# A change to a kernel

A Trainium2 kernel in raw Bass. Each change is traced through the code before it is run; then its result is given, and at the end why.

## The inputs

The reference program's inputs, by name, type and shape:

~~~text
x: float32 [3125, 128]
src: int32 [53125]
dst: int32 [53125]
edge_type_64: int32 [53125]
L0_gnn_W_self: float32 [128, 128]
L0_gnn_b_self: float32 [128]
L0_gnn_W_msg: float32 [128, 128]
L0_gnn_b_msg: float32 [128]
L0_gnn_rel_emb: float32 [64, 128]
L1_gnn_W1_l: float32 [128, 128]
L1_gnn_W1_r: float32 [128, 128]
L1_gnn_b1: float32 [128]
L1_gnn_W2_l: float32 [128, 128]
L1_gnn_W2_r: float32 [128, 128]
L1_gnn_b2: float32 [128]
~~~

## The kernel

This version passes the check below. Parts that the changes do not touch are left out, as marked.

~~~python
from contextlib import ExitStack
import math
import numpy as np
import concourse.bass as bass
from concourse import mybir
ALU = mybir.AluOpType
ACT = mybir.ActivationFunctionType
AX = mybir.AxisListType
F32 = mybir.dt.float32
F16 = mybir.dt.float16
I32 = mybir.dt.int32
P = 128
N = 3125
D = 128
E = 53125
RELATIONS = 64
REL_ROW = P - RELATIONS
GROUP = 4
PAIR = 2
PAIRS = GROUP // PAIR
TILES = 416
GROUPS = TILES // GROUP
FULL_TILES = E // P
REST = E - FULL_TILES * P
SLOTS = 2
RING = 2
BLOCKS = (N + P - 1) // P
TILE_W = 12
GROUP_W = 38
MOST_SHIFT = GROUP_W - TILE_W
HALVES = (slice(0, 13), slice(13, BLOCKS))
TILE_C = BLOCKS * TILE_W
TYPE_W = 19
TYPE_COL = (0, 5, 12, 19)
REL_C = (BLOCKS - 1 - HALVES[1].start) * GROUP_W
WIDTH = N + GROUP_W + 1
CHUNK = 512
CHUNKS = (N + CHUNK - 1) // CHUNK
LAST = N - CHUNK * (CHUNKS - 1)
SUB = CHUNK // P
ALL_CHUNKS = 3 * CHUNKS
SPLIT = 2048.0
SCALE = 256.0
LOADED = 2
NEXT = 4
LOW_AT, TYPE_AT, M_AT, WIN_AT = 0, P, 2 * P, 2 * P + TILE_C
HOT_C = WIN_AT + TYPE_W
LOW, TYPE, PLACED, OFFSET, FROM_BASE = range(5)
PART = 256
MARGIN = 22
EARLY_PARTS = 11
PACE = 8
READY = [math.ceil((PART * (h + 1) + MARGIN) * E / (N * P * GROUP)) for h in range(EARLY_PARTS)]
EARLY = EARLY_PARTS // 2
POSTED = EARLY - 1
DONE = [READY[2 * k + 1] + PACE for k in range(EARLY)]
X_PIECES = 5
X_PIECE = BLOCKS // X_PIECES
MOST_EDGES = 2048.0
MOST_VALUE = 60000.0
PEAKS = 10 + CHUNKS
EPS = 1e-5
NO_NODE = 4096
assert TYPE_COL[-1] + TYPE_W <= GROUP_W and GROUPS % (2 * NEXT) == 0
assert WIDTH % 2 == 0 and 13 * GROUP_W <= 512 and LAST <= P and CHUNKS == 7
assert N - (BLOCKS - 1) * P <= REL_ROW and X_PIECE * X_PIECES == BLOCKS
assert all(READY[h] + PACE < READY[h + 1] + 1 for h in range(EARLY_PARTS - 1))
assert READY[-1] + PACE < GROUPS and GROUPS % (4 * LOADED) == 0
def layer_of(q):
    return q // CHUNKS
def chunk_of(q):
    return q % CHUNKS
def nodes_of(q):
    return CHUNK if chunk_of(q) < CHUNKS - 1 else LAST
def tiles_of(q):
    return SUB if chunk_of(q) < CHUNKS - 1 else 1
def slot_of(q):
    return q % 2 if q >= EARLY else 0
def before(q):
    return q - 1 if q < EARLY else -1 if q == EARLY else q - 2
def summed_before(q):
    return q - 1 if q <= EARLY else -1 if q == EARLY + 1 else q - 2
def stored_in(slot):
    return 16 * ((CHUNKS + 1 - slot) // 2)
def normalised(q):
    return q if layer_of(q) == 0 else q - CHUNKS
def gnn_program(nc, x, src_t, dst_t, type_t, first_dst, rel_emb, w_msg, w_self, w1_l, w1_r,
                w2_l, w2_r, b_self, b_msg, b1, b2, x1_dram, h_dram, out):
    with ExitStack() as ctx:
        def sb(name, shape, dtype=F32):
            return ctx.enter_context(nc.sbuf_tensor(name, shape, dtype))
        def sem(name):
            return ctx.enter_context(nc.semaphore(name))
        A = sb("counts", [P, BLOCKS, WIDTH], F16)
        table0 = sb("table0", [P, BLOCKS, 2, D], F16)
        table1 = sb("table1", [P, BLOCKS, 2, D], F16)
        hot = sb("hot", [P, SLOTS, PAIRS, HOT_C, PAIR], F16)
        iota = sb("iota", [P, TILE_C, PAIR], F16)
        iota_type = sb("iota_type", [P, PAIRS, TYPE_W, PAIR], F16)
        edge = sb("edges", [P, 5, TILES], F16)
        next_node = sb("next_node", [P, GROUPS], F16)
        next_block = sb("next_block", [P, GROUPS], F16)
        next_hot = sb("next_hot", [P, 2, BLOCKS, NEXT], F16)
        base_i = sb("base", [P, GROUPS], I32)
        place_i = sb("place", [P, GROUPS, GROUP - 1], I32)
# ... lines 106 to 116 left out
        stats = sb("stats", [P, SUB, 6])
        moments = sb("moments", [P, SUB, 2])
        std = sb("std", [P, SUB])
        eps_col = sb("eps_col", [P, 1])
        peaks = sb("peaks", [P, PEAKS])
        limits = sb("limits", [P, PEAKS])
        over = sb("over", [P, PEAKS])
# ... lines 124 to 127 left out
            "p (b d) -> p b d", d=D)
        whole = A[:].rearrange("p b w -> p (b w)")
        lists = whole.bitcast(I32).rearrange("p (b w) -> p b w", b=BLOCKS)
        src_i, dst_i, type_i, block_i, first_i, start_i = (
            lists[:, block, WIDTH // 2 - TILES:WIDTH // 2] for block in range(6))
        later = hot[:].rearrange("p s h c t -> p (s h c t)").bitcast(F32)
        weights_later = later[:, 0:4 * D].rearrange("p (k d) -> p k d", d=D)
        sum_second = later[:, 4 * D:4 * D + CHUNK]
        new_second = later[:, 4 * D + CHUNK:4 * D + 2 * CHUNK]
        checks = later[:, 4 * D + 2 * CHUNK:4 * D + 2 * CHUNK + TILES]
        steps = later[:, 4 * D + 2 * CHUNK + TILES:4 * D + 2 * CHUNK + TILES + GROUPS]
        assert 4 * D + 2 * CHUNK + TILES + GROUPS <= SLOTS * HOT_C * GROUP // 2
        ident = new_first[:, 0:P]
        bias_in = scaled_flat[0:33].rearrange("p (k d) -> p k d", k=4)
        bias_rest = own_T[32:33, 0:3 * D].rearrange("p (k d) -> p k d", k=3)
        def by_tile(buffer):
            return buffer.rearrange("p (g t) -> p g t", t=GROUP)
        def sum_T(q):
            return (sum_first[:], sum_second)[slot_of(q)]
        def new(q):
            return (new_first[:], new_second)[slot_of(q)].rearrange("p (t d) -> p t d", d=D)
        scaled = scaled_flat[:].rearrange("p (t d) -> p t d", d=D)
        def rows(buffer, q):
            return buffer[0:LAST, 0, :] if tiles_of(q) == 1 else buffer
        def weight(layer, which):
# ... lines 153 to 156 left out
        def table_out(q):
            return (table1, table0)[layer_of(q)]
        def table_rows(table, q, part):
            first = chunk_of(q) * SUB
            if tiles_of(q) == 1:
                return table[0:LAST, first, part, :]
            return table[:, first:first + SUB, part, :]
        ps = ctx.enter_context(nc.psum_tensor("ps", [P, 8, 512], F32))
        DEG = 7
# ... lines 166 to 192 left out
        prep = sem("prep")
# ... lines 194 to 196 left out
        x_lo = sem("x_lo")
# ... lines 198 to 201 left out
        released = sem("released")
# ... lines 203 to 215 left out
        sigmoid_done = sem("sigmoid_done")
        ln_step = sem("ln_step")
        std_ready = sem("std_ready")
        rows_ready = sem("rows_ready")
        hi_ready = sem("hi_ready")
        lo_ready = sem("lo_ready")
        rows_stored = [sem(f"rows_stored{k}") for k in range(2)]
        check_step = sem("check_step")
# ... lines 224 to 226 left out
        flag_ready = sem("flag_ready")
        def wait_copied(eng, groups):
            for half in range(2):
                eng.wait_ge(copied[half], groups)
        free_words = whole.bitcast(F32)
        def placed(at, count, dtype=F32):
            piece = free_words[:, at:at + count]
            return (piece if dtype == F32 else piece.bitcast(dtype)), at + count
        g_iota, at = placed(0, N)
        g_hot, at = placed(at, N)
        g_mean_T, at = placed(at, N)
        g_rdeg, at = placed(at, N)
        g_rows_of_bias, at = placed(at, N)
        g_bias_rows = g_rows_of_bias[0:33]
        g_src, at = placed(at, TILES, I32)
        g_dst, at = placed(at, TILES, I32)
        g_type, at = placed(at, TILES, I32)
        g_dst_f, at = placed(at, TILES)
        g_index, at = placed(at, 2, I32)
        g_ones, at = placed(at, P)
        g_source, at = placed(at, D)
        g_relation, at = placed(at, D)
        g_own, at = placed(at, D)
        g_residual, at = placed(at, D)
        g_own_T, at = placed(at, P)
        g_mean_tile, at = placed(at, P)
        g_bias_tile, at = placed(at, P)
        g_sigmoid, at = placed(at, D)
        g_new, at = placed(at, D)
        g_stats, at = placed(at, 6)
        g_moments, at = placed(at, 2)
        g_std, at = placed(at, 1)
        g_flat, at = placed(at, 6 * D)
        g_weights = g_flat.rearrange("p (k d) -> p k d", k=6)
        g_flat, at = placed(at, 3 * D)
        g_bias_all = g_flat
        g_bias = g_flat[0:33].rearrange("p (k d) -> p k d", k=3)
        g_ident, at = placed(at, P)
        G_DENSE = slice(P, P + D)
        G_LOADS = 16 * (3 + 6 + 4)
# ... lines 267 to 420 left out
                    def dense(tile, size, layer=k - 1):
                        q = layer * BLOCKS + tile
                        hold(pe, gs_own, q * 32 + 32)
                        nc.tensor.transpose(ps[:, 7, 0:size], g_own[0:size],
                                            g_ident[0:size, 0:size]).then_inc(gs_turned, 1)
                        hold(pe, gs_own_T, q + 1)
                        to = ps[0:size, 7, G_DENSE]
                        keep = 33 if layer == 0 else 1
                        nc.tensor.matmul(to, g_mean_tile[:, 0:size],
                                         g_weights[:, 2 * layer, :], start=True, stop=False)
                        nc.tensor.matmul(to, g_own_T[:, 0:size], g_weights[:, 2 * layer + 1, :],
                                         start=False, stop=False)
                        nc.tensor.matmul(to, g_bias_tile[0:keep, 0:size],
                                         g_bias[0:keep, layer, :],
                                         start=False, stop=True).then_inc(gs_dense, 1)
# ... lines 436 to 495 left out
        block = ctx.enter_context(nc.Block())
# ... lines 497 to 531 left out
        def _(pool):
# ... lines 533 to 551 left out
            nc.gpsimd.memset(bias_sel[32:33, :], 1.0 / SPLIT).then_inc(constants, 1)
            nc.gpsimd.memset(rel_ones[REL_ROW:P, :], 1.0).then_inc(constants, 1)
            general_gpsimd(pool)
        @block.scalar
        def _(act):
            act.dma_start(first_i, first_dst.partition_broadcast(P)).then_inc(dst_in, 16)
            act.dma_start(type_i, type_t).then_inc(type_in, 16)
            def x_piece(piece):
                span = slice(piece * X_PIECE, (piece + 1) * X_PIECE)
                act.wait_ge(x_in[0], 16)
                if (piece + 1) * X_PIECE > BLOCKS // 2:
                    act.wait_ge(x_in[1], 48)
                nc.scalar.activation(table0[:, span, 0, :], stage_x[:, span], ACT.Copy,
                                     scale=SCALE).then_inc(x_hi, 1)
            def lead(q):
                nodes = nodes_of(q)
                act.wait_ge(agg_done, q + 1)
                if before(q) >= 0:
                    act.wait_ge(messages_done, before(q) + 1)
                if q == EARLY:
                    wait_copied(act, GROUPS)
                nc.scalar.activation(sum_T(q)[:, 0:nodes], ps[:, sums_bank(q), 0:nodes],
                                     ACT.Copy, scale=1.0 / SCALE).then_inc(sum_ready, 1)
            def turn_out(q):
                nodes = nodes_of(q)
                act.wait_ge(turned, q + 1)
                if q:
                    act.wait_ge(dense_done, q)
                else:
                    act.wait_ge(weights_ready, 3)
                nc.scalar.copy(own_T[:, 0:nodes], ps[:, turn_bank(q), 0:nodes]
                               ).then_inc(own_ready, 1)
            def scale(q):
                part = min(P, nodes_of(q))
                act.wait_ge(messages_done, q + 1)
                act.wait_ge(rdeg_ready, min(q, CHUNKS - 1) + 1)
                if q and layer_of(q - 1) == 1:
                    act.wait_ge(rows_ready, q)
                elif q:
                    act.wait_ge(y_ready, q)
                else:
                    act.wait_ge(weights_ready, 3)
                for t in range(tiles_of(q)):
                    tile = chunk_of(q) * SUB + t
                    last = nc.scalar.activation(
                        scaled[0:part, t], ps[0:part, messages_bank(q), t * D:(t + 1) * D],
                        ACT.Copy, scale=rdeg[0:part, tile:tile + 1])
                last.then_inc(messages_scaled, 1)
            def root(q):
                part = min(P, nodes_of(q))
                act.wait_ge(ln_step, 3 * normalised(q) + 2)
                if q:
                    act.wait_ge(rows_ready, q)
                nc.scalar.activation(std[0:part, 0:tiles_of(q)],
                                     moments[0:part, 0:tiles_of(q), 1],
                                     ACT.Sqrt, bias=eps_col[0:part]).then_inc(std_ready, 1)
            def gate(q):
                act.wait_ge(y_ready, q + 1)
                nc.scalar.activation(rows(scaled, q), rows(new(q), q), ACT.Sigmoid
                                     ).then_inc(sigmoid_done, 1)
            def high(q):
                act.wait_ge(rows_ready, q + 1)
                nc.scalar.activation(table_rows(table_out(q), q, 0), rows(new(q), q), ACT.Copy,
                                     scale=SCALE).then_inc(hi_ready, 1)
            act.wait_ge(base_ready, 1)
            for group in range(GROUPS):
# ... lines 618 to 628 left out
                if group < X_PIECES:
                    x_piece(group)
                for k in range(EARLY):
                    behind = group - DONE[k]
                    if behind == 1:
                        lead(k)
                    elif behind == 2:
                        turn_out(k)
                    elif behind == 8:
                        scale(k)
                    elif behind == 14:
                        root(k)
                    elif behind == 18:
                        high(k)
            for q in range(EARLY, ALL_CHUNKS):
                opens = chunk_of(q) == 0
# ... lines 645 to 662 left out
        @block.tensor
        def _(pe):
            def row(tile, at, width):
                return hot[:, tile // GROUP % SLOTS, tile % GROUP // PAIR, at:at + width,
                           tile % PAIR]
            def blocks_of(tile, half):
                return row(tile, M_AT, TILE_C).rearrange("p (b w) -> p b w", w=TILE_W)[
                    :, HALVES[half], :]
            def count(group, places):
                at = [slice(0, TILE_W)] + [bass.ds(value, TILE_W) for value in places]
                tiles = [GROUP * group + t for t in range(GROUP)]
                then, ends = group + 1, group == GROUPS - 1
                def blocks(half, t):
                    return nc.tensor.matmul(
                        window(group, half)[:, :, at[t]], row(tiles[t], LOW_AT, P),
# ... lines 678 to 710 left out
            def aggregate(q, blocks, first=0, width=None):
                table, nodes = table_in(q), nodes_of(q)
                width = width or nodes
                at = chunk_of(q) * CHUNK + first
                for b in blocks:
                    if q >= CHUNKS and chunk_of(q) == 0 and b % SUB == 0:
                        pe.wait_ge(lo_ready, (layer_of(q) - 1) * CHUNKS + b // SUB + 1)
                    if b == first == 0 and summed_before(q) >= 0:
                        pe.wait_ge(sum_ready, summed_before(q) + 1)
                    for part in range(2):
                        last = nc.tensor.matmul(
                            ps[:, sums_bank(q), first:first + width], table[:, b, part, :],
                            A[:, b, at:at + width], start=b == part == 0,
                            stop=b + 1 == BLOCKS and part == 1, skip_group_check=True)
                    if b + 1 == BLOCKS and first + width == nodes:
                        last.then_inc(agg_done, 1)
            def turn(q):
                if q:
                    pe.wait_ge(own_ready, q)
                else:
                    pe.wait_ge(weights_ready, 3)
                if q and turn_bank(q) == messages_bank(q - 1):
                    pe.wait_ge(messages_scaled, q)
                for t in range(tiles_of(q)):
                    size = min(P, nodes_of(q))
                    for part in range(2):
                        last = nc.tensor.matmul(
                            ps[:, turn_bank(q), t * P:t * P + size],
                            table_in(q)[:, chunk_of(q) * SUB + t, part, :], ident_h[:, 0:size],
                            start=part == 0, stop=part == 1, skip_group_check=True)
                last.then_inc(turned, 1)
            def count_degrees(q):
                if q:
                    pe.wait_ge(rdeg_ready, q)
                for t in range(tiles_of(q)):
                    size, tile = min(P, nodes_of(q)), q * SUB + t
                    last = nc.tensor.matmul(
                        ps[0:size, DEG, tile:tile + 1],
                        A[:, BLOCKS - 1, tile * P:tile * P + size], rel_ones[:, 0:1],
                        start=True, stop=True)
                last.then_inc(deg_done, 1)
            def dense(q, tiles):
# ... lines 753 to 780 left out
                if t + 1 == tiles_of(q):
                    last.then_inc(dense_done, 1)
            def all_tiles(q):
                return range(tiles_of(q))
            def parts(group):
                for h in range(EARLY_PARTS):
                    since = group - (READY[h] + 1)
                    if 0 <= since < PACE:
                        blocks = range(BLOCKS * since // PACE, BLOCKS * (since + 1) // PACE)
                        return h, blocks
                return None, ()
            pe.wait_ge(cleared, 1)
            pe.wait_ge(place_ready, 1)
            for group in range(GROUPS):
# ... lines 795 to 798 left out
                        skip_runtime_bounds_check_because="they have been clipped")[1]
                mine = group % LOADED * (GROUP - 1)
                count(group, places[mine:mine + GROUP - 1])
                part, blocks = parts(group)
                if part is not None:
                    if 0 in blocks:
                        wait_copied(pe, READY[part])
                        pe.wait_ge(x_lo, X_PIECES)
                    aggregate(part // 2, blocks, part % 2 * PART, PART)
                for k in range(EARLY):
                    behind = group - DONE[k]
                    if behind == 0:
                        turn(k)
                        count_degrees(k)
                    elif 3 <= behind < 3 + SUB:
                        dense(k, [behind - 3])
            wait_copied(pe, GROUPS)
            aggregate(EARLY, range(BLOCKS), PART, PART)
            turn(EARLY)
# ... lines 818 to 839 left out
        def _(dve):
            nc.vector.memset(stage_x[32:REL_ROW, BLOCKS - 1, :], 0.0).then_inc(pads_zero, 1)
            nc.vector.memset(next_node[:, GROUPS - 1:GROUPS], 0.0)
            nc.vector.memset(next_block[:, GROUPS - 1:GROUPS], 0.0)
            for slot in range(SLOTS):
                nc.vector.memset(hot[:, slot, :, TYPE_AT:TYPE_AT + P - RELATIONS, :], 0.0)
            for bank in range(2 * RING):
                last = nc.vector.memset(ps[:, bank, :], 0.0)
            last.then_inc(cleared, 1)
            early = GROUPS - 1
            def of_groups(count=GROUP):
                return base_i[:].unsqueeze(2).to_broadcast([P, GROUPS, count])
            dve.wait_ge(dst_in, 32)
            nc.vector.memset(first_i[:, 0:1], 0).then_inc(prep, 1)
            dve.wait_ge(prep, 1)
            nc.vector.tensor_scalar(base_i[:], by_tile(first_i)[:, :, 0], 0, N - 1, ALU.max,
                                    ALU.min).then_inc(base_ready, 1)
            dve.wait_ge(base_ready, 1)
            nc.vector.scalar_tensor_tensor(by_tile(start_i), of_groups(), float(MOST_SHIFT),
                                           by_tile(first_i), ALU.add, ALU.min).then_inc(prep, 1)
            nc.vector.tensor_tensor(by_tile(edge[:, FROM_BASE, :]), by_tile(dst_i), of_groups(),
                                    ALU.subtract).then_inc(prep, 1)
            dve.wait_ge(prep, 2)
            nc.vector.tensor_tensor(by_tile(start_i), by_tile(start_i), of_groups(), ALU.max
                                    ).then_inc(prep, 1)
            nc.vector.tensor_tensor(next_node[:, 0:early], by_tile(dst_i)[:, 0:early, GROUP - 1],
                                    base_i[:, 1:GROUPS], ALU.is_equal).then_inc(prep, 1)
            dve.wait_ge(prep, 4)
            nc.vector.tensor_tensor(edge[:, OFFSET, :], dst_i, start_i, ALU.subtract
                                    ).then_inc(prep, 1)
            nc.vector.tensor_tensor(place_i[:], by_tile(start_i)[:, :, 1:GROUP],
                                    of_groups(GROUP - 1), ALU.subtract
                                    ).then_inc(place_ready, 1)
            dve.wait_ge(src_in, 16)
            nc.vector.tensor_scalar(block_i, src_i, P.bit_length() - 1, None,
                                    ALU.arith_shift_right).then_inc(prep, 1)
            dve.wait_ge(prep, 7)
            nc.vector.scalar_tensor_tensor(edge[:, PLACED, :], block_i, float(TILE_W),
                                           edge[:, OFFSET, :], ALU.mult, ALU.add
                                           ).then_inc(prep, 1)
            nc.vector.scalar_tensor_tensor(edge[:, LOW, :], block_i, -float(P), src_i,
                                           ALU.mult, ALU.add).then_inc(prep, 1)
            nc.vector.scalar_tensor_tensor(next_block[:, 0:early],
                                           by_tile(block_i)[:, 0:early, GROUP - 1], float(P),
                                           next_node[:, 0:early], ALU.add, ALU.mult
                                           ).then_inc(prep, 1)
            dve.wait_ge(type_in, 16)
            nc.vector.tensor_scalar(edge[:, TYPE, :], type_i, 0, RELATIONS - 1, ALU.max, ALU.min
                                    ).then_inc(prep, 1)
            dve.wait_ge(prep, 11)
            dve.wait_ge(constants, 5)
            def one_hots(group):
                slot = group % SLOTS
                if group >= SLOTS:
                    dve.wait_ge(released, group - SLOTS + 1)
                if group % NEXT == 0:
                    nc.vector.tensor_tensor(
                        next_hot[:, group // NEXT % 2],
                        iota[:, P:P + BLOCKS, 0:1].to_broadcast([P, BLOCKS, NEXT]),
                        next_block[:, group:group + NEXT].unsqueeze(1).to_broadcast(
                            [P, BLOCKS, NEXT]), ALU.is_equal)
                for kind, at, width, numbers in (
                        (LOW, LOW_AT, P, None), (TYPE, TYPE_AT + REL_ROW, RELATIONS, None),
                        (PLACED, M_AT, TILE_C, None), (FROM_BASE, WIN_AT, TYPE_W, iota_type[:])):
                    if numbers is None:
                        numbers = iota[:, 0:width, :].unsqueeze(1).to_broadcast(
                            [P, PAIRS, width, PAIR])
                    last = nc.vector.tensor_tensor(
                        hot[:, slot, :, at:at + width, :], numbers,
                        edge[:, kind, group * GROUP:(group + 1) * GROUP].rearrange(
                            "p (h t) -> p h t", t=PAIR).unsqueeze(2).to_broadcast(
                            [P, PAIRS, width, PAIR]), ALU.is_equal)
                last.then_inc(v_hot, 1)
            def x_piece(piece):
                span = slice(piece * X_PIECE, (piece + 1) * X_PIECE)
                dve.wait_ge(x_hi, piece + 1)
                nc.vector.scalar_tensor_tensor(
                    table0[:, span, 1, :], stage_x[:, span], SCALE, table0[:, span, 0, :],
                    ALU.mult, ALU.subtract).then_inc(x_lo, 1)
            def constant(step):
                if step == 0:
# ... lines 921 to 959 left out
            CONSTANTS = 6
            def degrees(k):
                tiles = slice(k * SUB, k * SUB + tiles_of(k))
                part = min(P, nodes_of(k))
                dve.wait_ge(deg_done, k + 1)
                dve.wait_ge(deg_step, 2 * k + 1)
                nc.vector.tensor_copy(degree[0:part, tiles], ps[0:part, DEG, tiles]
                                      ).then_inc(deg_step, 1)
                dve.wait_ge(deg_step, 2 * k + 2)
                nc.vector.tensor_scalar(rdeg[:, tiles], degree[:, tiles], 1.0, None, ALU.max
                                        ).then_inc(deg_step, 1)
                dve.wait_ge(deg_step, 2 * k + 3)
                nc.vector.reciprocal(rdeg[:, tiles], rdeg[:, tiles]).then_inc(rdeg_ready, 1)
            def add_up(q):
# ... lines 974 to 981 left out
                nc.vector.tensor_tensor(rows(new(q), q), dense_rows(q), rows(scaled, q), ALU.add
                                        ).then_inc(y_ready, 1)
            def measure(q):
                size = min(P, nodes_of(q))
                dve.wait_ge(y_ready, q + 1)
                for t in range(tiles_of(q)):
                    last = nc.vector.bn_stats(stats[0:size, t], new(q)[0:size, t])
                last.then_inc(ln_step, 1)
            def combine(q):
                size = min(P, nodes_of(q))
                dve.wait_ge(ln_step, 3 * normalised(q) + 1)
                if q:
                    dve.wait_ge(rows_ready, q)
                for t in range(tiles_of(q)):
                    last = nc.vector.bn_aggr(moments[0:size, t], stats[0:size, t])
                last.then_inc(ln_step, 1)
            def invert(q):
                n, size = normalised(q), min(P, nodes_of(q))
                dve.wait_ge(std_ready, n + 1)
                nc.vector.reciprocal(std[0:size, 0:tiles_of(q)], std[0:size, 0:tiles_of(q)]
                                     ).then_inc(ln_step, 1)
            def normalise(q, tiles):
                n, size = normalised(q), min(P, nodes_of(q))
                dve.wait_ge(ln_step, 3 * n + 3)
                for t in tiles:
                    last = nc.vector.tensor_scalar(
                        new(q)[0:size, t], new(q)[0:size, t], moments[0:size, t, 0:1],
                        std[0:size, t:t + 1], ALU.subtract, ALU.mult)
                if t + 1 == tiles_of(q):
                    last.then_inc(rows_ready, 1)
            def swish(q):
                dve.wait_ge(sigmoid_done, chunk_of(q) + 1)
                nc.vector.tensor_tensor(rows(new(q), q), rows(new(q), q), rows(scaled, q),
                                        ALU.mult).then_inc(rows_ready, 1)
            def peak(q):
                dve.wait_ge(rows_ready, q + 1)
                size, at = min(P, nodes_of(q)), 10 + chunk_of(q)
                nc.vector.tensor_reduce(peaks[0:size, at:at + 1], new(q)[0:size, 0:tiles_of(q)],
                                        AX.XY, ALU.max, apply_absolute_value=True
                                        ).then_inc(check_step, 1)
            def low(q):
                dve.wait_ge(hi_ready, q + 1)
                dve.wait_ge(rows_ready, q + 1)
                nc.vector.scalar_tensor_tensor(
                    table_rows(table_out(q), q, 1), rows(new(q), q), SCALE,
                    table_rows(table_out(q), q, 0), ALU.mult, ALU.subtract
                ).then_inc(lo_ready, 1)
            def check_edges():
                within = by_tile(checks)
                from_base = by_tile(edge[:, FROM_BASE, :])
                floors = checks[:, 0:GROUPS]
                wait_copied(dve, GROUPS)
                nc.vector.memset(checks[:, FULL_TILES:TILES], 0.0).then_inc(check_step, 1)
                nc.vector.tensor_tensor(steps[:, 0:early], base_i[:, 1:GROUPS],
                                        base_i[:, 0:early], ALU.subtract).then_inc(check_step, 1)
                dve.wait_ge(check_step, 2)
                nc.vector.tensor_scalar(checks[:, 0:FULL_TILES], edge[:, OFFSET, 0:FULL_TILES],
                                        -(TILE_W - 1) / 2, None, ALU.add)
                nc.vector.tensor_scalar(checks[0:REST, FULL_TILES:TILES],
                                        edge[0:REST, OFFSET, FULL_TILES:TILES],
                                        -(TILE_W - 1) / 2, None, ALU.add).then_inc(check_step, 1)
                dve.wait_ge(check_step, 3)
                nc.vector.tensor_reduce(peaks[:, 0:1], checks, AX.X, ALU.max,
                                        apply_absolute_value=True).then_inc(check_step, 1)
# ... lines 1046 to 1051 left out
                nc.vector.tensor_scalar(within[0:REST, early:GROUPS, GROUP - 1],
                                        from_base[0:REST, early:GROUPS, GROUP - 1],
                                        middle, None, ALU.add).then_inc(check_step, 1)
                dve.wait_ge(check_step, 5)
                nc.vector.tensor_reduce(peaks[:, 9:10], checks, AX.X, ALU.max,
# ... lines 1057 to 1089 left out
                nc.vector.tensor_scalar(
                    peaks[:, 6:7], base_i[:, GROUPS - 1:GROUPS], -1.0, float(N - TILE_W),
                    ALU.mult, ALU.add).then_inc(check_step, 1)
                dve.wait_ge(check_step, 17)
                nc.vector.tensor_reduce(peaks[:, 5:6], floors, AX.X, ALU.max
# ... lines 1095 to 1100 left out
            CHECKS = 20
            for group in range(GROUPS):
                one_hots(group)
                if 3 <= group < 3 + X_PIECES:
                    x_piece(group - 3)
                if group == 3 + X_PIECES:
                    dve.wait_ge(x_lo, X_PIECES)
                    nc.vector.memset(table1[REL_ROW:P, BLOCKS - 1], 0.0)
                if 0 <= group - (4 + X_PIECES) < CONSTANTS:
                    constant(group - (4 + X_PIECES))
                for k in range(EARLY):
                    behind = group - DONE[k]
                    if behind == 4:
                        degrees(k)
                    elif behind == 11:
                        add_up(k)
                    elif behind == 12:
                        measure(k)
                    elif behind == 13:
                        combine(k)
                    elif behind == 17:
                        invert(k)
                    elif 18 <= behind < 18 + SUB // 2:
                        normalise(k, range(2 * (behind - 18), 2 * (behind - 17)))
                    elif behind == 22:
                        low(k)
            for q in range(EARLY - 1, ALL_CHUNKS):
                if EARLY <= q < CHUNKS:
                    degrees(q)
                if q == CHUNKS:
# ... lines 1131 to 1161 left out
def kernel(**inputs):
# ... lines 1163 to 1165 left out
    def lay(name, array):
        arrays[name] = np.ascontiguousarray(array)
# ... lines 1168 to 1187 left out
    args = {name: nc.dram_tensor(name, a.shape, mybir.dt.from_np(a.dtype),
                                 kind="ExternalInput").ap() for name, a in arrays.items()}
    for name, shape in (("x1_dram", (N, D)), ("h_dram", (N, D))):
        args[name] = nc.dram_tensor(name, shape, F32, kind="Internal").ap()
    args["out"] = nc.dram_tensor("out", (N, D), F32, kind="ExternalOutput").ap()
# ... lines 1193 to 1195 left out
~~~

## The check

Each version is built for the chip and then run in the instruction-level simulator with its race detector on. The run must end, and the outputs must be finite and agree with the reference within bounds. A version can fail by a data race, a semaphore race, a deadlock, NaN or inf, wrong values, a read of memory that it has not written, or a refusal by the build. The simulator fills memory that was never written with NaN and refuses most reads of bytes that still belong to an earlier tile. The race detector takes semaphore waits and drains, with what follows from them, as order. Queue order serves between TensorE's matmuls and transposes, except in the row-tile case below; on another engine it does not order a compute instruction's write after an earlier compute instruction's read, whatever the distance. It also counts as data races, when nothing orders them, two engines on one PSUM bank and 32-partition quadrant, reads included; two matmuls from different row tiles of one tiling mode into one bank and quadrant; and two Pool instructions in which different Q7 cores both read or both write the same 16 partitions, the cores being counted from each operand's start partition. A wait on an engine's compute instruction covers its earlier compute instructions. Most reads of SBUF or PSUM bytes last written under another tensor's name are refused, padding included.

## Change 1, to the kernel above

~~~diff
--- before.py
+++ after.py
@@ -22,7 +22,7 @@
 GROUPS = TILES // GROUP
 FULL_TILES = E // P
 REST = E - FULL_TILES * P
-SLOTS = 2
+SLOTS = 3
 RING = 2
 BLOCKS = (N + P - 1) // P
 TILE_W = 12
@@ -43,17 +43,44 @@
 SCALE = 256.0
 LOADED = 2
 NEXT = 4
-LOW_AT, TYPE_AT, M_AT, WIN_AT = 0, P, 2 * P, 2 * P + TILE_C
+TYPE_AT, LOW_AT, M_AT, WIN_AT = 0, P, 2 * P, 2 * P + TILE_C
 HOT_C = WIN_AT + TYPE_W
-LOW, TYPE, PLACED, OFFSET, FROM_BASE = range(5)
+PLACED, FROM_BASE = range(2)
+PIECE, PIECES = 64, 3
+assert RELATIONS == PIECE and REL_ROW + PIECES * PIECE == M_AT
+THIRD_SLOT = 12
 PART = 256
 MARGIN = 22
 EARLY_PARTS = 11
-PACE = 8
 READY = [math.ceil((PART * (h + 1) + MARGIN) * E / (N * P * GROUP)) for h in range(EARLY_PARTS)]
 EARLY = EARLY_PARTS // 2
 POSTED = EARLY - 1
-DONE = [READY[2 * k + 1] + PACE for k in range(EARLY)]
+def spread():
+    blocks, done, turns, tiles = [], [0] * EARLY, [0] * EARLY, [[0] * SUB for _ in range(EARLY)]
+    part, block, waiting = 0, 0, []
+    for group in range(GROUPS):
+        room = 4
+        if waiting and waiting[0][0] <= group:
+            k, t = waiting.pop(0)[1:]
+            room = 1
+            if t is None:
+                turns[k] = group
+                waiting = [(group + 2 + t, k, t) for t in range(SUB)]
+            else:
+                tiles[k][t] = group
+        first, count = block, 0
+        if part < EARLY_PARTS and group > READY[part]:
+            count = min(room, BLOCKS - block)
+        blocks.append((part, range(first, first + count)))
+        block += count
+        if block == BLOCKS:
+            if part % 2:
+                done[part // 2] = group
+                waiting.append((group + 1, part // 2, None))
+            part, block = part + 1, 0
+    return blocks, done, turns, tiles, (part, block)
+BEHIND, DONE, TURN, TILE, LEFT = spread()
+LAST_TILE = [groups[-1] for groups in TILE]
 X_PIECES = 5
 X_PIECE = BLOCKS // X_PIECES
 MOST_EDGES = 2048.0
@@ -64,8 +91,9 @@
 assert TYPE_COL[-1] + TYPE_W <= GROUP_W and GROUPS % (2 * NEXT) == 0
 assert WIDTH % 2 == 0 and 13 * GROUP_W <= 512 and LAST <= P and CHUNKS == 7
 assert N - (BLOCKS - 1) * P <= REL_ROW and X_PIECE * X_PIECES == BLOCKS
-assert all(READY[h] + PACE < READY[h + 1] + 1 for h in range(EARLY_PARTS - 1))
-assert READY[-1] + PACE < GROUPS and GROUPS % (4 * LOADED) == 0
+assert GROUPS % (4 * LOADED) == 0 and LEFT[0] == EARLY_PARTS - 1
+assert LAST_TILE[EARLY - 1] + 2 < GROUPS <= LAST_TILE[EARLY - 1] + 6
+assert LAST_TILE[POSTED - 1] + 19 < GROUPS
 def layer_of(q):
     return q // CHUNKS
 def chunk_of(q):
@@ -74,6 +102,10 @@
     return CHUNK if chunk_of(q) < CHUNKS - 1 else LAST
 def tiles_of(q):
     return SUB if chunk_of(q) < CHUNKS - 1 else 1
+def hot_slot(group):
+    return group % 2 if group < THIRD_SLOT else (group - THIRD_SLOT + 2) % SLOTS
+def hot_before(group):
+    return max((g for g in range(group) if hot_slot(g) == hot_slot(group)), default=-1)
 def slot_of(q):
     return q % 2 if q >= EARLY else 0
 def before(q):
@@ -94,10 +126,11 @@
         A = sb("counts", [P, BLOCKS, WIDTH], F16)
         table0 = sb("table0", [P, BLOCKS, 2, D], F16)
         table1 = sb("table1", [P, BLOCKS, 2, D], F16)
-        hot = sb("hot", [P, SLOTS, PAIRS, HOT_C, PAIR], F16)
+        hot = sb("hot", [P, SLOTS - 1, PAIRS, HOT_C, PAIR], F16)
         iota = sb("iota", [P, TILE_C, PAIR], F16)
         iota_type = sb("iota_type", [P, PAIRS, TYPE_W, PAIR], F16)
-        edge = sb("edges", [P, 5, TILES], F16)
+        edge = sb("edges", [P, 2, TILES], F16)
+        edge_row = sb("edge_rows", [P, TILES // PAIR, PIECES, PAIR], F16)
         next_node = sb("next_node", [P, GROUPS], F16)
         next_block = sb("next_block", [P, GROUPS], F16)
         next_hot = sb("next_hot", [P, 2, BLOCKS, NEXT], F16)
@@ -117,6 +150,7 @@
         stats = sb("stats", [P, SUB, 6])
         moments = sb("moments", [P, SUB, 2])
         std = sb("std", [P, SUB])
+        offset = sb("offset", [P, SUB])
         eps_col = sb("eps_col", [P, 1])
         peaks = sb("peaks", [P, PEAKS])
         limits = sb("limits", [P, PEAKS])
@@ -128,15 +162,19 @@
             "p (b d) -> p b d", d=D)
         whole = A[:].rearrange("p b w -> p (b w)")
         lists = whole.bitcast(I32).rearrange("p (b w) -> p b w", b=BLOCKS)
-        src_i, dst_i, type_i, block_i, first_i, start_i = (
-            lists[:, block, WIDTH // 2 - TILES:WIDTH // 2] for block in range(6))
+        src_i, dst_i, type_i, block_i, first_i, start_i, offset_i = (
+            lists[:, block, WIDTH // 2 - TILES:WIDTH // 2] for block in range(7))
+        third_at = EARLY * SUB - SUB
+        third_hot = table1[:, third_at:BLOCKS].rearrange("p b s d -> p (b s d)")[
+            :, 0:PAIRS * HOT_C * PAIR].rearrange("p (h c t) -> p h c t", h=PAIRS, t=PAIR)
+        hot_slots = (hot[:, 0], hot[:, 1], third_hot)
         later = hot[:].rearrange("p s h c t -> p (s h c t)").bitcast(F32)
         weights_later = later[:, 0:4 * D].rearrange("p (k d) -> p k d", d=D)
         sum_second = later[:, 4 * D:4 * D + CHUNK]
         new_second = later[:, 4 * D + CHUNK:4 * D + 2 * CHUNK]
         checks = later[:, 4 * D + 2 * CHUNK:4 * D + 2 * CHUNK + TILES]
         steps = later[:, 4 * D + 2 * CHUNK + TILES:4 * D + 2 * CHUNK + TILES + GROUPS]
-        assert 4 * D + 2 * CHUNK + TILES + GROUPS <= SLOTS * HOT_C * GROUP // 2
+        assert 4 * D + 2 * CHUNK + TILES + GROUPS <= (SLOTS - 1) * HOT_C * GROUP // 2
         ident = new_first[:, 0:P]
         bias_in = scaled_flat[0:33].rearrange("p (k d) -> p k d", k=4)
         bias_rest = own_T[32:33, 0:3 * D].rearrange("p (k d) -> p k d", k=3)
@@ -216,6 +254,7 @@
         sigmoid_done = sem("sigmoid_done")
         ln_step = sem("ln_step")
         std_ready = sem("std_ready")
+        offset_ready = sem("offset_ready")
         rows_ready = sem("rows_ready")
         hi_ready = sem("hi_ready")
         lo_ready = sem("lo_ready")
@@ -556,6 +595,7 @@
         def _(act):
             act.dma_start(first_i, first_dst.partition_broadcast(P)).then_inc(dst_in, 16)
             act.dma_start(type_i, type_t).then_inc(type_in, 16)
+            nc.scalar.activation(offset[0:1, 0:1], nc.const_aps.tensor(0.0, [1, 1], F32), ACT.Sqrt)
             def x_piece(piece):
                 span = slice(piece * X_PIECE, (piece + 1) * X_PIECE)
                 act.wait_ge(x_in[0], 16)
@@ -609,6 +649,13 @@
                 act.wait_ge(y_ready, q + 1)
                 nc.scalar.activation(rows(scaled, q), rows(new(q), q), ACT.Sigmoid
                                      ).then_inc(sigmoid_done, 1)
+            def normalise(q, tiles):
+                act.wait_ge(offset_ready, q + 1)
+                for t in tiles:
+                    last = nc.scalar.activation(new(q)[:, t], new(q)[:, t], ACT.Identity,
+                                                bias=offset[:, t:t + 1], scale=std[:, t:t + 1])
+                if t + 1 == SUB:
+                    last.then_inc(rows_ready, 1)
             def high(q):
                 act.wait_ge(rows_ready, q + 1)
                 nc.scalar.activation(table_rows(table_out(q), q, 0), rows(new(q), q), ACT.Copy,
@@ -629,16 +676,18 @@
                 if group < X_PIECES:
                     x_piece(group)
                 for k in range(EARLY):
-                    behind = group - DONE[k]
-                    if behind == 1:
+                    if group == DONE[k]:
                         lead(k)
-                    elif behind == 2:
+                    if group == TURN[k]:
                         turn_out(k)
+                    behind = group - LAST_TILE[k]
+                    if behind == 2:
+                        scale(k)
                     elif behind == 8:
-                        scale(k)
-                    elif behind == 14:
                         root(k)
-                    elif behind == 18:
+                    elif 13 <= behind < 13 + SUB // 2:
+                        normalise(k, range(2 * (behind - 13), 2 * (behind - 12)))
+                    elif behind == 15:
                         high(k)
             for q in range(EARLY, ALL_CHUNKS):
                 opens = chunk_of(q) == 0
@@ -663,8 +712,8 @@
         @block.tensor
         def _(pe):
             def row(tile, at, width):
-                return hot[:, tile // GROUP % SLOTS, tile % GROUP // PAIR, at:at + width,
-                           tile % PAIR]
+                return hot_slots[hot_slot(tile // GROUP)][
+                    :, tile % GROUP // PAIR, at:at + width, tile % PAIR]
             def blocks_of(tile, half):
                 return row(tile, M_AT, TILE_C).rearrange("p (b w) -> p b w", w=TILE_W)[
                     :, HALVES[half], :]
@@ -782,13 +831,6 @@
                     last.then_inc(dense_done, 1)
             def all_tiles(q):
                 return range(tiles_of(q))
-            def parts(group):
-                for h in range(EARLY_PARTS):
-                    since = group - (READY[h] + 1)
-                    if 0 <= since < PACE:
-                        blocks = range(BLOCKS * since // PACE, BLOCKS * (since + 1) // PACE)
-                        return h, blocks
-                return None, ()
             pe.wait_ge(cleared, 1)
             pe.wait_ge(place_ready, 1)
             for group in range(GROUPS):
@@ -799,19 +841,19 @@
                         skip_runtime_bounds_check_because="they have been clipped")[1]
                 mine = group % LOADED * (GROUP - 1)
                 count(group, places[mine:mine + GROUP - 1])
-                part, blocks = parts(group)
-                if part is not None:
+                for k in range(EARLY):
+                    if group == TURN[k]:
+                        turn(k)
+                        count_degrees(k)
+                    elif group in TILE[k]:
+                        dense(k, [TILE[k].index(group)])
+                part, blocks = BEHIND[group]
+                if len(blocks):
                     if 0 in blocks:
                         wait_copied(pe, READY[part])
                         pe.wait_ge(x_lo, X_PIECES)
                     aggregate(part // 2, blocks, part % 2 * PART, PART)
-                for k in range(EARLY):
-                    behind = group - DONE[k]
-                    if behind == 0:
-                        turn(k)
-                        count_degrees(k)
-                    elif 3 <= behind < 3 + SUB:
-                        dense(k, [behind - 3])
+            aggregate(EARLY, range(LEFT[1], BLOCKS), 0, PART)
             wait_copied(pe, GROUPS)
             aggregate(EARLY, range(BLOCKS), PART, PART)
             turn(EARLY)
@@ -841,12 +883,16 @@
             nc.vector.memset(stage_x[32:REL_ROW, BLOCKS - 1, :], 0.0).then_inc(pads_zero, 1)
             nc.vector.memset(next_node[:, GROUPS - 1:GROUPS], 0.0)
             nc.vector.memset(next_block[:, GROUPS - 1:GROUPS], 0.0)
-            for slot in range(SLOTS):
-                nc.vector.memset(hot[:, slot, :, TYPE_AT:TYPE_AT + P - RELATIONS, :], 0.0)
+            for slot in range(SLOTS - 1):
+                nc.vector.memset(hot_slots[slot][:, :, TYPE_AT:TYPE_AT + REL_ROW, :], 0.0)
             for bank in range(2 * RING):
                 last = nc.vector.memset(ps[:, bank, :], 0.0)
             last.then_inc(cleared, 1)
             early = GROUPS - 1
+            def by_pair(piece):
+                return edge_row[:, :, piece, :]
+            def in_pairs(listed):
+                return listed.rearrange("p (h t) -> p h t", t=PAIR)
             def of_groups(count=GROUP):
                 return base_i[:].unsqueeze(2).to_broadcast([P, GROUPS, count])
             dve.wait_ge(dst_in, 32)
@@ -865,47 +911,58 @@
             nc.vector.tensor_tensor(next_node[:, 0:early], by_tile(dst_i)[:, 0:early, GROUP - 1],
                                     base_i[:, 1:GROUPS], ALU.is_equal).then_inc(prep, 1)
             dve.wait_ge(prep, 4)
-            nc.vector.tensor_tensor(edge[:, OFFSET, :], dst_i, start_i, ALU.subtract
-                                    ).then_inc(prep, 1)
             nc.vector.tensor_tensor(place_i[:], by_tile(start_i)[:, :, 1:GROUP],
                                     of_groups(GROUP - 1), ALU.subtract
                                     ).then_inc(place_ready, 1)
+            nc.vector.tensor_tensor(offset_i, dst_i, start_i, ALU.subtract).then_inc(prep, 1)
             dve.wait_ge(src_in, 16)
             nc.vector.tensor_scalar(block_i, src_i, P.bit_length() - 1, None,
                                     ALU.arith_shift_right).then_inc(prep, 1)
             dve.wait_ge(prep, 7)
+            nc.vector.scalar_tensor_tensor(by_pair(1), in_pairs(block_i), -float(P), in_pairs(src_i),
+                                           ALU.mult, ALU.add).then_inc(prep, 1)
             nc.vector.scalar_tensor_tensor(edge[:, PLACED, :], block_i, float(TILE_W),
-                                           edge[:, OFFSET, :], ALU.mult, ALU.add
-                                           ).then_inc(prep, 1)
-            nc.vector.scalar_tensor_tensor(edge[:, LOW, :], block_i, -float(P), src_i,
-                                           ALU.mult, ALU.add).then_inc(prep, 1)
+                                           offset_i, ALU.mult, ALU.add).then_inc(prep, 1)
             nc.vector.scalar_tensor_tensor(next_block[:, 0:early],
                                            by_tile(block_i)[:, 0:early, GROUP - 1], float(P),
                                            next_node[:, 0:early], ALU.add, ALU.mult
                                            ).then_inc(prep, 1)
+            nc.vector.tensor_scalar(by_pair(2), by_pair(1), -float(PIECE), None, ALU.add
+                                    ).then_inc(prep, 1)
             dve.wait_ge(type_in, 16)
-            nc.vector.tensor_scalar(edge[:, TYPE, :], type_i, 0, RELATIONS - 1, ALU.max, ALU.min
+            nc.vector.tensor_scalar(by_pair(0), in_pairs(type_i), 0, RELATIONS - 1, ALU.max, ALU.min
                                     ).then_inc(prep, 1)
-            dve.wait_ge(prep, 11)
+            dve.wait_ge(prep, 12)
             dve.wait_ge(constants, 5)
             def one_hots(group):
-                slot = group % SLOTS
-                if group >= SLOTS:
-                    dve.wait_ge(released, group - SLOTS + 1)
+                rows = hot_slots[hot_slot(group)]
+                pairs = slice(group * PAIRS, (group + 1) * PAIRS)
+                if group == THIRD_SLOT:
+                    dve.wait_ge(x_lo, X_PIECES)
+                    nc.vector.memset(rows[:, :, TYPE_AT:TYPE_AT + REL_ROW, :], 0.0)
+                if hot_before(group) >= 0:
+                    dve.wait_ge(released, hot_before(group) + 1)
                 if group % NEXT == 0:
+                    if group >= 2 * NEXT:
+                        dve.wait_ge(released, group - NEXT)
                     nc.vector.tensor_tensor(
                         next_hot[:, group // NEXT % 2],
                         iota[:, P:P + BLOCKS, 0:1].to_broadcast([P, BLOCKS, NEXT]),
                         next_block[:, group:group + NEXT].unsqueeze(1).to_broadcast(
                             [P, BLOCKS, NEXT]), ALU.is_equal)
+                nc.vector.tensor_tensor(
+                    rows[:, :, TYPE_AT + REL_ROW:M_AT, :].rearrange(
+                        "p h (k c) t -> p h k c t", c=PIECE),
+                    iota[:, 0:PIECE, :].unsqueeze(1).unsqueeze(1).to_broadcast(
+                        [P, PAIRS, PIECES, PIECE, PAIR]),
+                    edge_row[:, pairs].unsqueeze(3).to_broadcast(
+                        [P, PAIRS, PIECES, PIECE, PAIR]), ALU.is_equal)
                 for kind, at, width, numbers in (
-                        (LOW, LOW_AT, P, None), (TYPE, TYPE_AT + REL_ROW, RELATIONS, None),
-                        (PLACED, M_AT, TILE_C, None), (FROM_BASE, WIN_AT, TYPE_W, iota_type[:])):
-                    if numbers is None:
-                        numbers = iota[:, 0:width, :].unsqueeze(1).to_broadcast(
-                            [P, PAIRS, width, PAIR])
+                        (PLACED, M_AT, TILE_C, iota[:].unsqueeze(1).to_broadcast(
+                            [P, PAIRS, TILE_C, PAIR])),
+                        (FROM_BASE, WIN_AT, TYPE_W, iota_type[:])):
                     last = nc.vector.tensor_tensor(
-                        hot[:, slot, :, at:at + width, :], numbers,
+                        rows[:, :, at:at + width, :], numbers,
                         edge[:, kind, group * GROUP:(group + 1) * GROUP].rearrange(
                             "p (h t) -> p h t", t=PAIR).unsqueeze(2).to_broadcast(
                             [P, PAIRS, width, PAIR]), ALU.is_equal)
@@ -1000,6 +1057,10 @@
                 dve.wait_ge(std_ready, n + 1)
                 nc.vector.reciprocal(std[0:size, 0:tiles_of(q)], std[0:size, 0:tiles_of(q)]
                                      ).then_inc(ln_step, 1)
+            def displace(q):
+                dve.wait_ge(ln_step, 3 * normalised(q) + 3)
+                nc.vector.scalar_tensor_tensor(offset[:], moments[:, :, 0], -1.0, std[:],
+                                               ALU.mult, ALU.mult).then_inc(offset_ready, 1)
             def normalise(q, tiles):
                 n, size = normalised(q), min(P, nodes_of(q))
                 dve.wait_ge(ln_step, 3 * n + 3)
@@ -1035,11 +1096,22 @@
                 nc.vector.tensor_tensor(steps[:, 0:early], base_i[:, 1:GROUPS],
                                         base_i[:, 0:early], ALU.subtract).then_inc(check_step, 1)
                 dve.wait_ge(check_step, 2)
-                nc.vector.tensor_scalar(checks[:, 0:FULL_TILES], edge[:, OFFSET, 0:FULL_TILES],
+                nc.vector.tensor_scalar(within[:, :, 0], from_base[:, :, 0],
                                         -(TILE_W - 1) / 2, None, ALU.add)
-                nc.vector.tensor_scalar(checks[0:REST, FULL_TILES:TILES],
-                                        edge[0:REST, OFFSET, FULL_TILES:TILES],
-                                        -(TILE_W - 1) / 2, None, ALU.add).then_inc(check_step, 1)
+                nc.vector.scalar_tensor_tensor(within[:, 0:early, 1:GROUP],
+                                               from_base[:, 0:early, 1:GROUP],
+                                               -(TILE_W - 1) / 2, place_i[:, 0:early],
+                                               ALU.add, ALU.subtract)
+                nc.vector.scalar_tensor_tensor(within[:, early:GROUPS, 1:GROUP - 1],
+                                               from_base[:, early:GROUPS, 1:GROUP - 1],
+                                               -(TILE_W - 1) / 2,
+                                               place_i[:, early:GROUPS, 0:GROUP - 2],
+                                               ALU.add, ALU.subtract)
+                nc.vector.scalar_tensor_tensor(within[0:REST, early:GROUPS, GROUP - 1],
+                                               from_base[0:REST, early:GROUPS, GROUP - 1],
+                                               -(TILE_W - 1) / 2,
+                                               place_i[0:REST, early:GROUPS, GROUP - 2],
+                                               ALU.add, ALU.subtract).then_inc(check_step, 1)
                 dve.wait_ge(check_step, 3)
                 nc.vector.tensor_reduce(peaks[:, 0:1], checks, AX.X, ALU.max,
                                         apply_absolute_value=True).then_inc(check_step, 1)
@@ -1103,27 +1175,27 @@
                 one_hots(group)
                 if 3 <= group < 3 + X_PIECES:
                     x_piece(group - 3)
-                if group == 3 + X_PIECES:
-                    dve.wait_ge(x_lo, X_PIECES)
-                    nc.vector.memset(table1[REL_ROW:P, BLOCKS - 1], 0.0)
                 if 0 <= group - (4 + X_PIECES) < CONSTANTS:
                     constant(group - (4 + X_PIECES))
                 for k in range(EARLY):
-                    behind = group - DONE[k]
-                    if behind == 4:
+                    if group == TURN[k] + 5:
                         degrees(k)
-                    elif behind == 11:
+                    behind = group - LAST_TILE[k]
+                    if behind == 6:
                         add_up(k)
+                    elif behind == 7:
+                        measure(k)
+                    elif behind == 8:
+                        combine(k)
                     elif behind == 12:
-                        measure(k)
+                        invert(k)
                     elif behind == 13:
-                        combine(k)
-                    elif behind == 17:
-                        invert(k)
-                    elif 18 <= behind < 18 + SUB // 2:
-                        normalise(k, range(2 * (behind - 18), 2 * (behind - 17)))
-                    elif behind == 22:
+                        displace(k)
+                    elif behind == 19:
                         low(k)
+            wait_copied(dve, GROUPS)
+            nc.vector.memset(table1[32:REL_ROW, BLOCKS - 1], 0.0)
+            nc.vector.memset(table1[REL_ROW:P, BLOCKS - 1], 0.0)
             for q in range(EARLY - 1, ALL_CHUNKS):
                 if EARLY <= q < CHUNKS:
                     degrees(q)
~~~

### Trace

1. Hunks in order.
   - Constants: `SLOTS` becomes 3. The columns become type 0..127, low 128..255, M 256..555, window 556..574. `spread()` replaces `PACE`.
   - `hot_slot` and `hot_before` are new.
   - Buffers: `edge` shrinks to 2 rows, and `edge_row` and `offset` are new. `offset_i` sits in block 6 of `A`, and the third hot slot sits in `table1[:, 16:25]`.
   - ACT gets a warming Sqrt and `normalise`; its stages are retimed. PE puts turn/dense before aggregate.
   - DVE preparation is reordered, and `one_hots` fuses type and low.
   - DVE gets `displace` and new edge-check arithmetic; the `table1` zeroing moves behind the loop.

2. Schedule by hand. One node is 0.033203 groups, so `READY` = 10, 18, 27, 35, 44, 52, 61, 69, 78, 86, 95.
   - Part 0 takes groups 11..17 and part 1 takes 19..25, so DONE[0]=25, TURN=26, tiles 28..31.
   - Part 2 has one block in each of 28..31, then ends at 37. Part 3 takes 38..44, TURN 45, tiles 47..50.
   - The rest follow: DONE 61, 78, 95; TURN 62, 79, 96; last tiles 67, 84, 101.
   - Part 10 gets 1, 4, 1, 1, 1, 1, 4, 4 blocks in groups 96..103. That is 17, so LEFT=(10,17).
   - The asserts hold: 103 < 104 <= 107, and 84+19 = 103 < 104. No turn is popped while dense entries wait, so reassigning `waiting` loses nothing.

3. Is chunk 5 summed whole? `aggregate(EARLY, range(LEFT[1], BLOCKS), 0, PART)` adds blocks 17..24, then columns 256..511 start. That start clears bits but not data, and the first half is complete by then. Block 0 at group 96 waits for `sum_ready` 5, which `lead(4)` gives after ACT's group 95. That lead needs only PE work through 95, so there is no cycle.

4. Does the third slot fit? Nine blocks of 256 elements are 2304; the slot needs 2·575·2 = 2300. In-loop `high` and `low` reach only k=3, blocks 12..15, since 101+15 exceeds 103. `stage_x` is defined in left-out lines; the old zeroing of `table1` behind `x_lo` suggests that it shares this memory. Group 12 does `wait_ge(x_lo, X_PIECES)` before the first write, and each `x_lo` follows an `x_hi`, so both readers are finished.

5. Slot reuse: group 12 uses slot 2 (before = -1), 13 uses 0 (before = 10, wait 11), 14 uses 1 (before = 11), 15 uses 2 (before = 12), and 103 uses 0 (before = 100). Each wait is `hot_before + 1`. PE picks the same slot through `hot_slot`. The zero columns 0..63 are set once per slot and never rewritten.

6. `next_hot` has two buffers of four groups. At group 8 buffer 0 was used by groups 0..3; `wait_ge(released, 4)` covers them. At 100 the need is groups 92..95, and the wait is 96. Exact.

7. Fused comparison. Columns 64..127 compare with type, 128..191 with low, 192..255 with low-64, matching the new `TYPE_AT` and `LOW_AT`. Is a pattern of four free dimensions legal? The output's k, c and t are contiguous and fold to two dimensions. `edge_row` has pair step 6 and piece step 2, which fold to [2,6],[0,64],[1,2]. The iota folds to [0,2],[0,3],[1,128]. No operand needs more than three; whether the builder folds them is unseen. All starts are at partition 0.

8. Preparation counts. `offset_i` is increment 6, `block_i` 7, then `wait_ge(prep, 7)`; then `by_pair(1)` 8, PLACED 9, next_block 10, `by_pair(2)` 11, `by_pair(0)` 12, and the closing wait is 12. `place_i` still follows the wait for 4. `offset_i` occupies late words of block 6, and ACT copies there only after `v_hot`.

9. `by_pair(2)` reads `by_pair(1)` with no wait between them. Is it stale? Two full DVE operations lie between. The Trainium skill's VectorE page records that a semaphore or one intervening DVE operation removes the same-engine stale read. The check's stated limit concerns a write after an earlier read, which this is not. This supports the access less firmly than a wait would.

10. ACT `normalise`: DVE `displace` forms -mean·rstd after `ln_step` 3n+3, and ACT waits for `offset_ready`. The result is x·rstd - mean·rstd, the same value.
    - `root(q)` rewrites `std` after `rows_ready` q, now ACT's own completed normalise.
    - `combine(q)` rewrites `moments` behind the same wait.
    - `displace(q)` rewrites `offset` after `std_ready`, which comes from an ACT instruction behind normalise(q-1). That chain orders the warming write too.
    - The increments of `rows_ready` pass from ACT (q 0..3) to DVE (q 4 on). `combine(4)` waits for 4 first, so they cannot mix.

11. Is `new` overwritten too soon? `low(0)` reads it at DVE group 50 and `add_up(1)` writes at 56. `one_hots(56)` waits for `released` 54, and PE's group 53 needed hot data issued after `low(0)`. The left-out waits of `add_up` are not needed for this DVE pair.

12. Cross-engine stages for k=0: scale at ACT 33 needs degrees at DVE 31. add_up at 37, measure 38 and combine 39 feed root at ACT 39. invert 43 and displace 44 feed normalise at ACT 44 and 45, high 46, low 50. No engine waits for a later trip of another. For k=4, scale is at 103 and add_up is left to the tail, as before.

13. Zeroing. After `wait_copied(dve, GROUPS)`, partitions 32..63 and 64..127 of block 24 are cleared. Chunk 6 later fills partitions 0..52 of it; 53..127 stay zero. Chunks 4 and 5 rewrite blocks 16..23 completely. `high(4)` waits for a `rows_ready` increment issued after these memsets, and the last third-slot group is 102, so PE's reads are over.

14. Edge check: start equals base for t=0, and otherwise offset = from_base - place. The pieces cover tiles 0..414 and 5 partitions of tile 415. The memset on tile 415 is ordered by `check_step` 2, and still only one increment is added.

15. Space: 4160 bytes of edges become 1664 + 2496, the same, and `offset` adds 16. The total cannot be formed from the printed lines, but growth is slight. Left-out lines using removed names cannot be judged.

16. No fault was reached. The riskiest access is `by_pair(2)` reading `by_pair(1)`, kept apart by the two intervening DVE operations. Next is the slot inside `table1`, closed by `dve.wait_ge(x_lo, X_PIECES)` and `wait_copied(dve, GROUPS)`. The forecast is a pass, with remaining doubt on that read and on folding of the fused operand.

Verdict before the run: it passes the check (chance of passing: 77 in 100).

### Result

The version failed with a data race.

~~~text
RaceCondition: Single-core race (core 0)
READ(edge_rows) without proper synchronization with prior op WRITE(edge_rows) which is DVE instruction #19, but this READ is only synchronized with DVE instructions through #18.
Prior Instruction I-11121 : DVE TensorScalarPtr wait:S[prep]>=7 out=[dt.float16@edge_rows_set+2:[[1248, 128], [6, 208], [1, 2]]] in=[dt.int32@counts_set+5912:[[39550, 128], [1, 416]], -128, dt.int32@counts_set+1166:[[39550, 128], [1, 416]]] op0=AluOpType.mult reverse0=False op1=AluOpType.add reverse1=False apply_transpose=False is_tensor_scalar_addr=False is_scalar_tensor_tensor=True is_tensor_tensor_scan=False negate_second_output=False  update:S[prep]++1
Current Instruction I-11124 : DVE TensorScalarPtr out=[dt.float16@edge_rows_set+4:[[1248, 128], [6, 208], [1, 2]]] in=[dt.float16@edge_rows_set+2:[[1248, 128], [6, 208], [1, 2]], -64] op0=AluOpType.add reverse0=False op1=AluOpType.bypass reverse1=False apply_transpose=False is_tensor_scalar_addr=False is_scalar_tensor_tensor=False is_tensor_tensor_scan=False negate_second_output=False  update:S[prep]++1
~~~

## Trying a fix

Step 9 found this read. DVE #19, I-11121, is `by_pair(1)` (offset +2, `prep` 8); I-11124 is `by_pair(2)` reading offset +2 with sync only through #18. Two intervening instructions are no order to the detector. A wait for 8 supplies it.

~~~diff
--- before.py
+++ after.py
@@ -928,4 +928,5 @@
                                            next_node[:, 0:early], ALU.add, ALU.mult
                                            ).then_inc(prep, 1)
+            dve.wait_ge(prep, 8)
             nc.vector.tensor_scalar(by_pair(2), by_pair(1), -float(PIECE), None, ALU.add
                                     ).then_inc(prep, 1)
~~~

`by_pair(1)` is the eighth increment of `prep`, so the new wait orders its write before the read. Increments 9 and 10 are ordered after the eighth in the same engine, and no count or byte changes, so the closing 12 still holds. Everything the wait needs is already issued, so it cannot deadlock. The other printed reads of fresh results have waits. The remaining risk is a fault after preparation that this early stop hid, in the third slot or the left-out lines. Chance of passing: 83 in 100.

The patched version passed the check.

The pass confirms that the wait for 8 removes the reported race and that, under this check, it hid no second fault. The patched version was not run on a chip. The patch cures the fault with the exact count and keeps all of the change. It gives up the freedom of `by_pair(2)`, and of what follows it on DVE, to start before increment 8 arrives. Placing the wait before `next_block` would also serve, but would hold that instruction too.

## Why change 1 failed

The deciding rule is in the check's statement: semaphore waits and drains, with what follows from them, give order, and among compute instructions queue order serves only between TensorE's matmuls and transposes, except in the row-tile case. The passing kernel wrote `edge[:, LOW, :]` in a similar instruction, but read it only in `one_hots`, after `dve.wait_ge(prep, 11)`.

For the chip, the Trainium skill's VectorE page says that DRAIN does not make such a read safe, but that one intervening DVE operation removed the staleness in its measurements. Two stand between here, so likely only the checker objects. This exact sequence was not run on a chip.

The trace in hindsight. Step 9 found the exact pair, "`by_pair(2)` reads `by_pair(1)` with no wait between them", and then closed it wrongly. It used a chip measurement about an intervening operation to answer a check that counts only waits and drains. It also took the sentence on "a write after an earlier read" as the whole limit. That sentence adds a case; it does not make queue order serve a DVE read after a write.

The printed counts, which step 8 has right, were enough. The last wait before the read is 7, the producer is increment 8, and `dve.wait_ge(prep, 12)` comes after the read.

Step 16 repeated the error by calling the pair "kept apart by the two intervening DVE operations". The recounted schedule, slots and prep numbers in steps 2, 5 and 8 hold. The trace named no second fault, and the patched version passed with none showing.

To carry over. When a change makes an instruction on an engine other than TensorE read what an earlier instruction of the same engine wrote, look for a wait or a drain between them, or for order that follows from one. With a semaphore, compare the count that the waits before the read ask for with the increment of the producer, or of a later compute instruction of its engine. Intervening operations may spare the chip, but do not satisfy a checker that counts only waits and drains.
